# Macaron transformer block: causal multi-head attention between two routed expert feed-forwards

A Trainium2 kernel in raw Bass, and a series of changes to it. Each change is traced through the code, then its result is given.

The kernel processes 16 chunks of 512 tokens, each through a routed feed-forward, causal attention over 16 heads, and a second routed feed-forward. Every engine walks the same list `steps(c)` for c from -2 to 17, with c from 2 to 13 in a hardware loop that takes two chunks a trip, and runs only the branches that belong to it. TensorE fills `up_ps`, `down_ps`, `score_ps`, `o_ps` and one `shared_ps` that many steps use in turn; ScalarE and VectorE drain them, GpSimd works on results in SBUF, and the sync engine moves data through DRAM. Counting semaphores order the engines: most waits compare a semaphore with a number computed from the chunk, head or expert. `shared_filled` and `shared_emptied` pass `shared_ps` from one step in `SHARED` to the next.

## The inputs

The reference program's inputs, by name, type and shape:

~~~text
L0_attn_x: float32 [32, 256, 128]
L0_attn_Wq: float32 [128, 128]
L0_attn_bq: float32 [128]
L0_attn_Wk: float32 [128, 128]
L0_attn_bk: float32 [128]
L0_attn_Wv: float32 [128, 128]
L0_attn_bv: float32 [128]
L0_attn_Wo: float32 [128, 128]
L0_attn_bo: float32 [128]
L0_ffn_Wr: float32 [128, 8]
L0_ffn_br: float32 [8]
L0_ffn_W1: float32 [8, 128, 256]
L0_ffn_b1: float32 [8, 256]
L0_ffn_W2: float32 [8, 256, 128]
L0_ffn_b2: float32 [8, 128]
~~~

## The kernel

This version passes the check below. Parts that the changes do not touch are left out, as marked.

~~~python
import concourse.bass as bass
from concourse import mybir
from contextlib import ExitStack
F32 = mybir.dt.float32
F32R = mybir.dt.float32r
BF16 = mybir.dt.bfloat16
ALU = mybir.AluOpType
ACT = mybir.ActivationFunctionType
AX = mybir.AxisListType
P = 128
D = 128
T = 256
B = 32
CH = 512
TT = CH // P
NC = B * T // CH
H, HD = 16, 8
E, HID = 8, 256
EPS = 1e-5
QSCALE = 1.0 / float(HD) ** 0.5
PIECES = 6
ROWS_QK = PIECES * HD
ROWS_A = ROWS_QK + 2
ROWS_B = ROWS_A + 3
HSLOT = 16
LOOP_FROM, LOOP_TO = 2, 14
def call_ff1(k):
    return k if k < 2 else 2 * k - 2
def call_ff2(k):
    return 2 * k + 3 if k < NC - 2 else 16 + k
def steps(c):
    def there(k):
        return 0 <= k < NC
    att_b = {19: [0], 20: [1], 21: [2], 22: [3, 4], 23: [5], 24: [6], 25: [7, 8], 26: [9], 27: [10],
# ... lines 35 to 38 left out
    for k in range(32):
# ... lines 40 to 59 left out
        if there(c - 1):
            if k == 1:
                out.append(("pv", c - 1, 3))
                out.append(("seed_x2", c - 1))
            if 3 <= k <= 6:
                out.append(("normalise", c - 1, k - 3))
            if k == 7:
                out.append(("transpose_o", c - 1))
            if k == 8:
                out.append(("project_o", c - 1))
                out.append(("ln_stats", 2, c - 1))
            if k == 9:
                out.append(("ln_apply", 2, c - 1))
            if k == 10:
                out.append(("transpose_x", 2, c - 1))
            if k == 11:
                out.append(("route", 2, c - 1))
            if k == 13:
                out.append(("transpose_g", 2, c - 1))
            if k == 14:
                out.append(("bias_down", 2, c - 1))
        if there(c) and k == 16:
            out.append(("split_max", c))
        if there(c) and k == 17:
            out.append(("send_max", c))
        if there(c + 1):
            if k == 18:
                out.append(("ln_stats", 0, c + 1))
            if k == 19:
                out.append(("ln_apply", 0, c + 1))
            if k == 20:
                out.append(("transpose_x", 0, c + 1))
            if k == 21:
                out.append(("project_q", c + 1))
            if k == 22:
                out.append(("project_k", c + 1))
            if k == 23:
                out.append(("project_v", c + 1))
        if there(c + 2):
            if k == 24:
                out.append(("ln_stats", 1, c + 2))
            if k == 25:
                out.append(("ln_apply", 1, c + 2))
            if k == 26:
                out.append(("transpose_x", 1, c + 2))
            if k == 27:
                out.append(("route", 1, c + 2))
            if k == 29:
                out.append(("transpose_g", 1, c + 2))
            if k == 30:
                out.append(("bias_down", 1, c + 2))
    return out
SHARED = ("normalise", "transpose_o", "project_o", "transpose_x", "route", "transpose_g", "bias_down",
          "send_max", "project_q", "project_k", "project_v")
SHARED_AT = {s: n for n, s in enumerate(s for c in range(-2, NC + 2) for s in steps(c) if s[0] in SHARED)}
def macaron_kernel(nc, x, wq, bq, wk, bk, wv, bv, wo, bo, wr, br, w1, b1, w2, b2,
# ... lines 116 to 118 left out
    with ExitStack() as ctx:
        def sb(name, shape, dt=F32):
            return ctx.enter_context(nc.sbuf_tensor(name, shape, dt))
        def sem(name):
            return ctx.enter_context(nc.semaphore(name))
# ... lines 124 to 192 left out
        up_ps = ctx.enter_context(nc.psum_tensor("up_ps", [P, 2, CH], F32))
        down_ps = ctx.enter_context(nc.psum_tensor("down_ps", [P, 2, TT, D], F32))
        score_ps = ctx.enter_context(nc.psum_tensor("score_ps", [P, 2, CH], F32))
        o_ps = ctx.enter_context(nc.psum_tensor("o_ps", [P, CH], F32))
        shared_ps = ctx.enter_context(nc.psum_tensor("shared_ps", [P, CH], F32))
# ... lines 198 to 219 left out
        ksplit = sem("ksplit")
        qk_out = sem("qk_out")
        qk_in = sem("qk_in")
        max_filled = sem("max_filled")
        max_taken = sem("max_taken")
        max_step = sem("max_step")
        max_in = sem("max_in")
        exp_filled = sem("exp_filled")
        exp_done = sem("exp_done")
        pv_filled = sem("pv_filled")
        o_copied = sem("o_copied")
        rec_done = sem("rec_done")
        held = sem("held")
        x2_seeded = sem("x2_seeded")
        LOADS = 26
        GATE_STEPS, SPLIT_STEPS, MAX_STEPS = 10, 4, 5
        block = ctx.enter_context(nc.Block())
        class Phase:
            def __init__(self, c, i=None):
                self.c, self.i = c, i
            def count(self, f):
                if self.i is None:
                    return f(0)
                return f(0) + self.i * (f(2) - f(0))
        def phases(eng, body):
            for c in range(-2, LOOP_FROM):
                body(Phase(c))
            with eng.Fori(0, (LOOP_TO - LOOP_FROM) // 2) as i:
                for c in range(LOOP_FROM, LOOP_FROM + 2):
                    body(Phase(c, i))
            for c in range(LOOP_TO, NC + 2):
                body(Phase(c))
        def shared_count(ph, s):
            def f(o):
                at = s[:-1] + (s[-1] + o,) if s[0] in ("transpose_x", "route", "transpose_g", "bias_down", "transpose_o",
                                                       "project_o", "send_max", "project_q", "project_k",
                                                       "project_v") else (s[0], s[1] + o, s[2])
                return SHARED_AT[at] + 1
            return ph.count(f)
        def call(which, k):
            return call_ff1(k) if which == 1 else call_ff2(k)
        def hold(eng):
            eng.sem_inc(held, 1)
        def ln_count(ph, which, k, per):
            return ph.count(lambda o: per * (k + o if which == 0 else call(which, k + o)))
        @block.sync
        def _(sp):
            for dst, src in ((w1_f[:, :], w1), (w2_sb[:, :, :, :], w2), (b1_sb[:, :], b1), (b2_sb[:, :], b2),
                             (wr_sb[:, :], wr), (br_bc[:, :], br.partition_broadcast(P)),
                             (wqk_f[:, 0, :], wq), (wqk_f[:, 1, :], wk), (wv_sb[:, :], wv), (wo_sb[:, :], wo),
                             (bq_sb[:, :], bq), (bk_sb[:, :], bk), (bv_bc[:, :], bv.partition_broadcast(P)),
                             (bo_bc[:, :], bo.partition_broadcast(P)), (id_f[:, :], ident), (id_b[:, :], ident_b),
                             (mask_sb[:, :], mask_b), (tri_sb[:, :, :].rearrange("p e f -> p (e f)"),
                                                       tri.partition_broadcast(P))):
                sp.dma_start(dst, src).then_inc(loaded, 16)
            for st, rows in ((q_st, qrows), (k_st, krows)):
                sp.dma_start(st[0][ROWS_QK:64, :, :], rows).then_inc(loaded, 16)
            for st, rows in ((q_st, qrows), (k_st, krows)):
                for i, a in ((0, 1), (1, 0), (1, 1)):
                    sp.dma_start(st[i][64 * a + ROWS_QK:64 * a + 64, :, :], rows).then_inc(loaded, 16)
            for k in range(2):
                sp.dma_start(x_in[:, k, :, :], x_v[k]).then_inc(x_loaded[k], 16)
            def body(ph):
                for s in steps(ph.c):
                    if s[0] == "load_x":
                        k = s[1]
                        sp.wait_ge(shared_emptied, shared_count(ph, ("bias_down", 1, k - 2)))
                        hold(sp)
                        sp.dma_start(x_in[:, k % 2, :, :], x_v[ph.count(lambda o: k + o)])\
                            .then_inc(x_loaded[k % 2], 16)
                    if s[0] == "store":
                        k = s[1]
                        sp.wait_ge(down_added, ph.count(lambda o: 16 * call_ff2(k + o) + 16))
                        hold(sp)
                        sp.dma_start(out_v[ph.count(lambda o: k + o)], y_out[:, k % 2, :, :])\
                            .then_inc(out_stored[k % 2], 16)
                    if s[0] == "send_max":
                        c = s[1]
                        sp.wait_ge(shared_emptied, shared_count(ph, s))
                        hold(sp)
                        for a in range(2):
                            for piece in range(3):
                                row = 64 * a + ROWS_A + piece
                                src = piece * H + a * (H // 2)
                                sp.dma_start(q_st[c % 2][row:row + 1, :, :], mx_t[src:src + H // 2, :])\
                                    .then_inc(max_in, 16)
                    if s[0] == "project_v":
                        c = s[1]
                        sp.wait_ge(qsplit, ph.count(lambda o: SPLIT_STEPS * (c + o + 1)))
                        hold(sp)
                        for z, part, dup in ((zq, q_part, False), (zk, k_part, True)):
                            if dup:
                                sp.wait_ge(ksplit, ph.count(lambda o: SPLIT_STEPS * (c + o + 1)))
                                hold(sp)
                                src = (part[:, 0:1, :].broadcast_to([P, 3, CH]),
                                       part[:, 1:2, :].broadcast_to([P, 2, CH]), part[:, 2:3, :])
                            else:
                                src = (part[:, 0:3, :], part[:, 0:2, :], part[:, 0:1, :])
                            for (r0, r1), sr in zip(((0, 3), (3, 5), (5, 6)), src):
                                sp.dma_start(z[c % 2, :, r0:r1, :], sr).then_inc(qk_out, 16)
                        sp.wait_ge(qk_out, ph.count(lambda o: 96 * (c + o + 1)))
                        hold(sp)
                        if c >= 2:
                            sp.wait_ge(exp_filled, ph.count(lambda o: H * (c + o - 1)))
                            hold(sp)
                        for z, st in ((zq, q_st), (zk, k_st)):
                            zr = z[c % 2].rearrange("(t a d) r n -> a (d r) t n", a=2, d=HD)
                            for a in range(2):
                                sp.dma_start(st[c % 2][64 * a:64 * a + ROWS_QK, :, :], zr[a]).then_inc(qk_in, 16)
            phases(sp, body)
            for k in range(2):
                sp.wait_ge(out_stored[k], 16 * NC // 2)
        @block.gpsimd
        def _(pool):
            for st in v_st:
                nc.gpsimd.memset(st[:, :, :, :], 0.0)
            nc.gpsimd.memset(minus_half[:, :], -0.5).then_inc(cleared, 1)
            pool.wait_ge(cleared, 1)
            for st in v_st:
                last = nc.gpsimd.memset(st[:, :, :, HD:HD + 1], 1.0)
            last.then_inc(cleared, 1)
            pool.wait_ge(loaded, 16 * LOADS)
            def body(ph):
                for s in steps(ph.c):
                    if s[0] == "ln_stats":
                        which, k = s[1], s[2]
                        m = min(which, 1)
                        pool.wait_ge(moments_done[m], ln_count(ph, which, k, TT) + TT)
                        hold(pool)
                        nc.gpsimd.tensor_scalar(var_eps[:, m, :], mv[:, m, :, 1], EPS, None, ALU.add)\
                            .then_inc(var_done[m], 1)
                        pool.wait_ge(var_done[m], ln_count(ph, which, k, 1) + 1)
                        nc.gpsimd.tensor_tensor(rstd[:, m, :], var_eps[:, m, :], minus_half[:, :], ALU.pow)\
                            .then_inc(rstd_done[m], 1)
                    if s[0] == "seed_x2":
                        c = s[1]
                        pool.wait_ge(down_added, ph.count(lambda o: 16 * call_ff1(c + o) + 16))
                        if c >= 2:
                            pool.wait_ge(shared_emptied, shared_count(ph, ("bias_down", 2, c - 2)))
                        nc.gpsimd.tensor_tensor(x2[:, c % 2, :, :], x1[:, c % 2, :, :],
                                                bo_bc[:, :].unsqueeze(1).broadcast_to([P, TT, D]), ALU.add)\
                            .then_inc(x2_seeded, 1)
                    if s[0] == "project_k":
                        c = s[1]
                        def step(n):
                            return ph.count(lambda o: SPLIT_STEPS * (c + o) + n)
                        pool.wait_ge(shared_emptied, shared_count(ph, s))
                        if c >= 1:
                            pool.wait_ge(qk_out, ph.count(lambda o: 96 * (c + o)))
                        hold(pool)
                        nc.gpsimd.tensor_copy(k_part[:, 0, :], k_f[:, :]).then_inc(ksplit, 1)
                        pool.wait_ge(ksplit, step(1))
                        nc.gpsimd.tensor_tensor(k_rest[:, :], k_f[:, :], k_part[:, 0, :], ALU.subtract)\
                            .then_inc(ksplit, 1)
                        pool.wait_ge(ksplit, step(2))
                        hold(pool)
                        nc.gpsimd.tensor_copy(k_part[:, 1, :], k_rest[:, :]).then_inc(ksplit, 1)
                        pool.wait_ge(ksplit, step(3))
                        nc.gpsimd.tensor_tensor(k_part[:, 2, :], k_rest[:, :], k_part[:, 1, :], ALU.subtract)\
                            .then_inc(ksplit, 1)
            phases(pool, body)
        @block.scalar
        def _(act):
            act.wait_ge(loaded, 16 * LOADS)
            act.wait_ge(weights_split, 5)
            def body(ph):
                for s in steps(ph.c):
                    if s[0] == "up":
                        which, k, t = s[1:]
                        tile = ph.count(lambda o: HSLOT * call(which, k + o) + t)
                        act.wait_ge(up_filled, tile + 1)
                        if HSLOT * call(which, k) + t >= 4:
# ... lines 392 to 394 left out
                    if s[0] == "score_exp":
# ... lines 396 to 399 left out
                        nc.scalar.activation(prob[:, h % 8, :, :, :].rearrange("p b s n -> p b (s n)"),
                                             score_ps[:, :, 0:3 * P], ACT.Exp).then_inc(exp_done, 1)
                    if s[0] == "pv":
                        c, g = s[1], s[2]
# ... lines 404 to 407 left out
                    if s[0] == "transpose_x":
# ... lines 409 to 414 left out
                        elif call(which, k) >= 1:
                            act.wait_ge(xsplit[1], ph.count(lambda o: 2 * call(which, k + o)))
                        nc.scalar.activation(xt[:, m, :], shared_ps[:, :], ACT.Copy).then_inc(shared_emptied, 1)
                    if s[0] == "route":
                        which, k = s[1], s[2]
                        act.wait_ge(gate_step, ph.count(lambda o: GATE_STEPS * call(which, k + o) + 2))
                        nc.scalar.activation(expd[:, :, :], below[:, :, :], ACT.Exp).then_inc(gate_exp, 1)
                    if s[0] == "transpose_g":
# ... lines 423 to 450 left out
        def _(dve):
            dve.wait_ge(loaded, 16 * LOADS)
            w1_hi_f, w1_hi_r = w1_hi[:, :].bitcast(F32), w1_hi[:, :]
            nc.vector.tensor_copy(w1_hi_r, w1_f[:, :]).then_inc(weights_split, 1)
# ... lines 455 to 460 left out
            def body(ph):
                for s in steps(ph.c):
                    if s[0] == "down":
# ... lines 464 to 466 left out
                        acc = x1 if which == 1 else y_out
                        at = ph.count(lambda o: HSLOT * call(which, k + o) + t)
                        dve.wait_ge(down_filled, at + 1)
                        if e >= 1:
                            dve.wait_ge(down_added, at - 1)
                        elif half == 0:
                            dve.wait_ge(shared_emptied, shared_count(ph, ("bias_down", which, k)))
                        for tt in (2 * half, 2 * half + 1):
                            last = nc.vector.scalar_tensor_tensor(
                                out=acc[:, k % 2, tt, :], in0=down_ps[:, half, tt % 2, :],
                                scalar=gates[:, n % 2, tt, e:e + 1], in1=acc[:, k % 2, tt, :],
                                op0=ALU.mult, op1=ALU.add)
                        last.then_inc(down_added, 1)
                    if s[0] == "ln_stats":
                        which, k = s[1], s[2]
                        m = min(which, 1)
                        src = (x1, x_in, x2)[which]
                        if which == 0:
                            dve.wait_ge(down_added, ph.count(lambda o: 16 * call_ff1(k + o) + 16))
                        elif which == 1:
                            dve.wait_ge(x_loaded[k % 2], ph.count(lambda o: 16 * ((k + o) // 2 + 1)))
                        else:
                            dve.wait_ge(shared_emptied, shared_count(ph, ("project_o", k)))
                        for tt in range(TT):
                            nc.vector.bn_stats(stats[:, m, tt, :], src[:, k % 2, tt, :]).then_inc(stats_done[m], 1)
                        dve.wait_ge(stats_done[m], ln_count(ph, which, k, TT) + TT)
                        first = k == 0 and which < 2
                        if not first:
                            dve.wait_ge(rstd_done[m], ln_count(ph, which, k, 1))
                        hold(dve)
                        for tt in range(TT):
                            nc.vector.bn_aggr(mv[:, m, tt, :], stats[:, m, tt, :]).then_inc(moments_done[m], 1)
                    if s[0] == "ln_apply":
                        which, k = s[1], s[2]
                        m = min(which, 1)
                        src = (x1, x_in, x2)[which]
                        dve.wait_ge(rstd_done[m], ln_count(ph, which, k, 1) + 1)
                        dve.wait_ge(moments_done[m], ln_count(ph, which, k, TT) + TT)
                        if which == 0 and k >= 1:
                            dve.wait_ge(shared_filled, shared_count(ph, ("transpose_x", 0, k - 1)))
                        elif which == 2 or which == 1 and k >= 1:
                            dve.wait_ge(xsplit[1], ph.count(lambda o: 2 * call(which, k + o)))
                        for tt in range(TT):
                            nc.vector.tensor_scalar(xn[:, m, tt, :], src[:, k % 2, tt, :], mv[:, m, tt, 0:1],
                                                    rstd[:, m, tt:tt + 1], ALU.subtract, ALU.mult)\
                                .then_inc(xn_done[m], 1)
                    if s[0] == "transpose_x":
                        which, k = s[1], s[2]
                        m = min(which, 1)
                        dve.wait_ge(shared_emptied, shared_count(ph, s))
                        if which == 0:
# ... lines 518 to 520 left out
                        else:
                            n = call(which, k)
                            hi, lo = xf_hi[:, n % 2, :], xf_lo[:, n % 2, :]
                            if n >= 2:
                                dve.wait_ge(up_filled, ph.count(lambda o: HSLOT * (call(which, k + o) - 1)))
                        nc.vector.tensor_copy(hi, xt[:, m, :]).then_inc(xsplit[m], 1)
                        dve.wait_ge(xsplit[m], ln_count(ph, which, k, 2) + 1)
                        nc.vector.tensor_tensor(lo, xt[:, m, :], hi.bitcast(F32), ALU.subtract)\
                            .then_inc(xsplit[m], 1)
                    if s[0] == "route":
                        which, k = s[1], s[2]
                        n = call(which, k)
                        def step(j):
                            dve.wait_ge(gate_step, ph.count(lambda o: GATE_STEPS * call(which, k + o) + j))
                        dve.wait_ge(shared_filled, shared_count(ph, s))
                        if n >= 1:
                            dve.wait_ge(gate_exp, ph.count(lambda o: call(which, k + o)))
                        nc.vector.tensor_tensor(logit[:, :, :],
                                                shared_ps[:, 0:TT * E].rearrange("p (t e) -> p t e", e=E),
# ... lines 540 to 562 left out
                        step(7)
                        dve.wait_ge(gate_exp, ph.count(lambda o: call(which, k + o) + 1))
                        nc.vector.scalar_tensor_tensor(out=chosen[:, :, :], in0=rank[:, :, :], scalar=1.5,
                                                       in1=expd[:, :, :], op0=ALU.is_lt, op1=ALU.mult)\
# ... lines 567 to 589 left out
                        def step(j):
                            dve.wait_ge(qsplit, ph.count(lambda o: SPLIT_STEPS * (c + o) + j))
# ... lines 592 to 615 left out
                        last.then_inc(shared_emptied, 1)
                    if s[0] == "score_max":
                        c, h = s[1], s[2]
                        dve.wait_ge(max_filled, ph.count(lambda o: H * (c + o) + h + 1))
                        if c >= 1 and h == 0:
                            dve.wait_ge(max_step, ph.count(lambda o: MAX_STEPS * (c + o - 1) + 1))
                        nc.vector.tensor_reduce(out=mx[:, 1::2, h], in_=score_ps[:, :, P:3 * P], op=ALU.max, axis=AX.X)
                        nc.vector.tensor_reduce(out=mx[:, 0::2, h], in_=score_ps[:, :, 0:P], op=ALU.max, axis=AX.X)\
                            .then_inc(max_taken, 1)
                    if s[0] == "split_max":
                        c = s[1]
                        def step(j):
                            dve.wait_ge(max_step, ph.count(lambda o: MAX_STEPS * (c + o) + j))
                        dve.wait_ge(max_taken, ph.count(lambda o: H * (c + o) + H))
                        flat = neg_mx[:, :, :, :].rearrange("p t a h -> p t (a h)")
                        rest = mx_rest[:, :].rearrange("p (t h) -> p t h", h=H)
                        nc.vector.tensor_scalar(neg_mx[:, :, :, :],
                                                mx[:, :, :].rearrange("p t (h a) -> p t a h", a=2), -1.0, None,
                                                ALU.mult).then_inc(max_step, 1)
                        step(1)
                        if c >= 1:
                            dve.wait_ge(shared_filled, shared_count(ph, ("send_max", c - 1)))
                        nc.vector.tensor_copy(mx_part[:, :, 0, :], flat).then_inc(max_step, 1)
                        step(2)
# ... lines 640 to 656 left out
                    if s[0] == "project_o":
# ... lines 658 to 660 left out
                        nc.vector.tensor_tensor(x2[:, c % 2, :, :], shared_ps[:, :].rearrange("p (t d) -> p t d", d=D),
                                                x2[:, c % 2, :, :], ALU.add).then_inc(shared_emptied, 1)
            phases(dve, body)
        @block.tensor
        def _(pe):
            pe.wait_ge(loaded, 16 * LOADS)
            pe.wait_ge(weights_split, 5)
            mm, tr = nc.tensor.matmul, nc.tensor.transpose
            def three(out, hi, lo, x_hi, x_lo):
                mm(out, hi, x_hi, start=True, stop=False)
                mm(out, hi, x_lo, start=False, stop=False)
                return mm(out, lo, x_hi, start=False, stop=True)
            def body(ph):
                for s in steps(ph.c):
                    if s[0] in SHARED and SHARED_AT[s] > 0:
                        pe.wait_ge(shared_emptied, shared_count(ph, s) - 1)
                    if s[0] == "up":
                        which, k, t = s[1:]
                        n = call(which, k)
                        tile = ph.count(lambda o: HSLOT * call(which, k + o) + t)
                        if t == 0:
                            pe.wait_ge(xsplit[1], ph.count(lambda o: 2 * call(which, k + o) + 2))
                        if HSLOT * n + t >= 2:
                            pe.wait_ge(up_relued, tile - 1)
                        w = slice(t * P, (t + 1) * P)
                        three(up_ps[:, t % 2, :], w1_hi[:, w], w1_lo[:, w], xf_hi[:, n % 2, :], xf_lo[:, n % 2, :])\
                            .then_inc(up_filled, 1)
                    if s[0] == "down":
                        which, k, t = s[1:]
                        e, half = t // 2, t % 2
                        at = ph.count(lambda o: HSLOT * call(which, k + o) + t)
                        if half == 0:
                            pe.wait_ge(up_relued, at + 2)
                        if HSLOT * call(which, k) + t >= 2:
                            pe.wait_ge(down_added, at - 1)
                        for tt in (2 * half, 2 * half + 1):
                            for j in range(2):
                                last = mm(down_ps[:, half, tt % 2, :], hid[:, (2 * e + j) % 4, tt * P:(tt + 1) * P],
                                          w2_sb[:, e, j, :], start=j == 0, stop=j == 1)
                        last.then_inc(down_filled, 1)
                    if s[0] == "transpose_x":
                        which, k = s[1], s[2]
                        m = min(which, 1)
                        pe.wait_ge(xn_done[m], ln_count(ph, which, k, TT) + TT)
                        for tt in range(TT):
                            last = tr(shared_ps[:, tt * P:(tt + 1) * P], xn[:, m, tt, :], id_f[:, :])
                        last.then_inc(shared_filled, 1)
                    if s[0] == "route":
                        pe.wait_ge(shared_emptied, shared_count(ph, ("transpose_x", s[1], s[2])))
                        for tt in range(TT):
                            last = mm(shared_ps[:, tt * E:(tt + 1) * E], xt[:, 1, tt * P:(tt + 1) * P], wr_sb[:, :],
                                      start=True, stop=True)
                        last.then_inc(shared_filled, 1)
                    if s[0] == "transpose_g":
                        which, k = s[1], s[2]
                        n = call(which, k)
                        pe.wait_ge(gates_done, ph.count(lambda o: call(which, k + o) + 1))
                        hold(pe)
                        for tt in range(TT):
# ... lines 720 to 726 left out
                    if s[0] in ("project_q", "project_k"):
                        c, j = s[1], int(s[0] == "project_k")
                        pe.wait_ge(xsplit[0], ph.count(lambda o: 2 * (c + o) + 2))
                        three(shared_ps[:, :], wqk_hi[:, j, :], wqk_lo[:, j, :], xa_hi[:, :], xa_lo[:, :])\
                            .then_inc(shared_filled, 1)
# ... lines 732 to 736 left out
                    if s[0] == "score_max":
                        c, h = s[1], s[2]
                        if h == 0:
                            pe.wait_ge(qk_in, ph.count(lambda o: 64 * (c + o + 1)))
                            if c >= 1:
                                pe.wait_ge(exp_done, ph.count(lambda o: H * (c + o)))
                        else:
                            pe.wait_ge(max_taken, ph.count(lambda o: H * (c + o) + h))
                        rows = slice(64 * (h % 2), 64 * (h % 2) + ROWS_A)
                        q, k = q_st[c % 2], k_st[c % 2]
# ... lines 747 to 754 left out
                    if s[0] == "send_max":
                        c = s[1]
                        pe.wait_ge(max_step, ph.count(lambda o: MAX_STEPS * (c + o + 1)))
                        hold(pe)
                        for tt in range(TT):
                            last = tr(shared_bf[0:3 * H, tt * P:(tt + 1) * P], mx_part[:, tt, :, :], id_b[:, :])
                        last.then_inc(shared_filled, 1)
                    if s[0] == "score_exp":
                        c, h = s[1], s[2]
                        if h == 0:
                            pe.wait_ge(max_in, ph.count(lambda o: 96 * (c + o + 1)))
                            pe.wait_ge(max_taken, ph.count(lambda o: H * (c + o) + H))
                        else:
                            pe.wait_ge(exp_done, ph.count(lambda o: H * (c + o) + h))
                        rows = slice(64 * (h % 2), 64 * (h % 2) + ROWS_B)
                        q, k = q_st[c % 2], k_st[c % 2]
                        for b in range(2):
                            for j, cols in ((0, slice(0, 2 * P)), (1, slice(2 * P, 3 * P))):
                                mm(score_ps[:, b, cols], k[rows, h // 2, b * T + j * P:b * T + (j + 1) * P],
                                   q[rows, h // 2, b * T + j * P:(b + 1) * T], start=True, stop=False)
                                last = mm(score_ps[:, b, cols.start:cols.start + P], mask_sb[:, :], id_b[:, :],
                                          start=False, stop=True)
                        last.then_inc(exp_filled, 1)
                    if s[0] == "pv":
                        c, g = s[1], s[2]
                        pe.wait_ge(exp_done, ph.count(lambda o: H * (c + o) + 4 * g + 4))
                        if 4 * c + g >= 1:
                            pe.wait_ge(o_copied, ph.count(lambda o: 4 * (c + o) + g))
                        for b in range(2):
                            for j in range(2):
                                for hh in range(4):
                                    h = 4 * g + hh
                                    p = prob[:, h % 8, b, 0:2, :] if j == 0 else prob[:, h % 8, b, 2:3, :]
                                    last = mm(o_ps[32 * hh:32 * hh + 32, b * T + j * P:(b + 1) * T],
                                              v_st[c % 2][:, 2 * b + j, h, :], p, start=j == 0, stop=j == 1)
                        last.then_inc(pv_filled, 1)
                    if s[0] == "normalise":
                        c, tt = s[1], s[2]
                        if tt == 0:
                            pe.wait_ge(o_copied, ph.count(lambda o: 4 * (c + o) + 4))
                        for g in range(4):
                            last = tr(shared_ps[:, g * P:(g + 1) * P], o_t[:, g, tt * P:(tt + 1) * P], id_f[:, :])
# ... lines 797 to 807 left out
def kernel(L0_attn_x, L0_attn_Wq, L0_attn_bq, L0_attn_Wk, L0_attn_bk, L0_attn_Wv, L0_attn_bv, L0_attn_Wo,
# ... lines 809 to 831 left out
    pos = np.tile(np.arange(T, dtype=np.float32), 2)
# ... lines 833 to 839 left out
    for name, arr in a.items():
        arrays[name + "_dram"] = arr
        args.append(nc.dram_tensor(name + "_dram", arr.shape, mybir.dt.from_np(arr.dtype), kind="ExternalInput").ap())
    for name in ("zq", "zk"):
        args.append(nc.dram_tensor(name, [2, P, PIECES, CH], BF16, kind="Internal").ap())
    args.append(nc.dram_tensor("out_dram", [B * T, D], F32, kind="ExternalOutput").ap())
# ... lines 846 to 849 left out
~~~

## The check

Each version is built for the chip and then run in the instruction-level simulator with its race detector on. The run must end, and the outputs must be finite and agree with the reference within bounds. A version can fail by a data race (a PSUM bank conflict among them), a semaphore race, a deadlock, NaN or inf, wrong values, a read of memory that it has not written, or a refusal by the build. The simulator fills memory that was never written with NaN and refuses most reads of bytes that still belong to an earlier tile.

## Change 1, to the kernel above

~~~diff
--- before.py
+++ after.py
@@ -67,9 +67,7 @@
                 out.append(("transpose_o", c - 1))
             if k == 8:
                 out.append(("project_o", c - 1))
-                out.append(("ln_stats", 2, c - 1))
-            if k == 9:
-                out.append(("ln_apply", 2, c - 1))
+                out.append(("ln", 2, c - 1))
             if k == 10:
                 out.append(("transpose_x", 2, c - 1))
             if k == 11:
@@ -79,14 +77,10 @@
             if k == 14:
                 out.append(("bias_down", 2, c - 1))
         if there(c) and k == 16:
-            out.append(("split_max", c))
-        if there(c) and k == 17:
             out.append(("send_max", c))
         if there(c + 1):
             if k == 18:
-                out.append(("ln_stats", 0, c + 1))
-            if k == 19:
-                out.append(("ln_apply", 0, c + 1))
+                out.append(("ln", 0, c + 1))
             if k == 20:
                 out.append(("transpose_x", 0, c + 1))
             if k == 21:
@@ -97,9 +91,7 @@
                 out.append(("project_v", c + 1))
         if there(c + 2):
             if k == 24:
-                out.append(("ln_stats", 1, c + 2))
-            if k == 25:
-                out.append(("ln_apply", 1, c + 2))
+                out.append(("ln", 1, c + 2))
             if k == 26:
                 out.append(("transpose_x", 1, c + 2))
             if k == 27:
@@ -226,6 +218,7 @@
         max_in = sem("max_in")
         exp_filled = sem("exp_filled")
         exp_done = sem("exp_done")
+        causal_done = sem("causal_done")
         pv_filled = sem("pv_filled")
         o_copied = sem("o_copied")
         rec_done = sem("rec_done")
@@ -341,7 +334,7 @@
             pool.wait_ge(loaded, 16 * LOADS)
             def body(ph):
                 for s in steps(ph.c):
-                    if s[0] == "ln_stats":
+                    if s[0] == "ln":
                         which, k = s[1], s[2]
                         m = min(which, 1)
                         pool.wait_ge(moments_done[m], ln_count(ph, which, k, TT) + TT)
@@ -377,6 +370,15 @@
                         pool.wait_ge(ksplit, step(3))
                         nc.gpsimd.tensor_tensor(k_part[:, 2, :], k_rest[:, :], k_part[:, 1, :], ALU.subtract)\
                             .then_inc(ksplit, 1)
+                    if s[0] == "score_exp":
+                        c, h = s[1], s[2]
+                        pool.wait_ge(exp_done, ph.count(lambda o: H * (c + o) + h + 1))
+                        hold(pool)
+                        for seg in (0, 2):
+                            diag = prob[:, h % 8, :, seg, :]
+                            last = nc.gpsimd.affine_select(out=diag, in_=diag, compare_op=ALU.is_ge, fill=0.0, base=0,
+                                                           pattern=[[0, 2], [1, P]], channel_multiplier=-1)
+                        last.then_inc(causal_done, 1)
             phases(pool, body)
         @block.scalar
         def _(act):
@@ -473,11 +475,11 @@
                             dve.wait_ge(shared_emptied, shared_count(ph, ("bias_down", which, k)))
                         for tt in (2 * half, 2 * half + 1):
                             last = nc.vector.scalar_tensor_tensor(
-                                out=acc[:, k % 2, tt, :], in0=down_ps[:, half, tt % 2, :],
+                                out=acc[:, k % 2, tt, :], in0=down_ps[:, e % 2, tt, :],
                                 scalar=gates[:, n % 2, tt, e:e + 1], in1=acc[:, k % 2, tt, :],
                                 op0=ALU.mult, op1=ALU.add)
                         last.then_inc(down_added, 1)
-                    if s[0] == "ln_stats":
+                    if s[0] == "ln":
                         which, k = s[1], s[2]
                         m = min(which, 1)
                         src = (x1, x_in, x2)[which]
@@ -496,15 +498,11 @@
                         hold(dve)
                         for tt in range(TT):
                             nc.vector.bn_aggr(mv[:, m, tt, :], stats[:, m, tt, :]).then_inc(moments_done[m], 1)
-                    if s[0] == "ln_apply":
-                        which, k = s[1], s[2]
-                        m = min(which, 1)
-                        src = (x1, x_in, x2)[which]
                         dve.wait_ge(rstd_done[m], ln_count(ph, which, k, 1) + 1)
                         dve.wait_ge(moments_done[m], ln_count(ph, which, k, TT) + TT)
                         if which == 0 and k >= 1:
                             dve.wait_ge(shared_filled, shared_count(ph, ("transpose_x", 0, k - 1)))
-                        elif which == 2 or which == 1 and k >= 1:
+                        elif which > 0 and not first:
                             dve.wait_ge(xsplit[1], ph.count(lambda o: 2 * call(which, k + o)))
                         for tt in range(TT):
                             nc.vector.tensor_scalar(xn[:, m, tt, :], src[:, k % 2, tt, :], mv[:, m, tt, 0:1],
@@ -622,7 +620,7 @@
                         nc.vector.tensor_reduce(out=mx[:, 1::2, h], in_=score_ps[:, :, P:3 * P], op=ALU.max, axis=AX.X)
                         nc.vector.tensor_reduce(out=mx[:, 0::2, h], in_=score_ps[:, :, 0:P], op=ALU.max, axis=AX.X)\
                             .then_inc(max_taken, 1)
-                    if s[0] == "split_max":
+                    if s[0] == "send_max":
                         c = s[1]
                         def step(j):
                             dve.wait_ge(max_step, ph.count(lambda o: MAX_STEPS * (c + o) + j))
@@ -691,11 +689,11 @@
                         at = ph.count(lambda o: HSLOT * call(which, k + o) + t)
                         if half == 0:
                             pe.wait_ge(up_relued, at + 2)
-                        if HSLOT * call(which, k) + t >= 2:
-                            pe.wait_ge(down_added, at - 1)
+                            if HSLOT * call(which, k) + t >= 4:
+                                pe.wait_ge(down_added, at - 2)
                         for tt in (2 * half, 2 * half + 1):
                             for j in range(2):
-                                last = mm(down_ps[:, half, tt % 2, :], hid[:, (2 * e + j) % 4, tt * P:(tt + 1) * P],
+                                last = mm(down_ps[:, e % 2, tt, :], hid[:, (2 * e + j) % 4, tt * P:(tt + 1) * P],
                                           w2_sb[:, e, j, :], start=j == 0, stop=j == 1)
                         last.then_inc(down_filled, 1)
                     if s[0] == "transpose_x":
~~~

The change merges the layer-norm and max steps, adds a GpSimd `affine_select` on `prob` that signals `causal_done`, and indexes `down_ps` by expert parity with one `down_added` wait per expert. Two things are to be checked: whether each `down_ps` region is drained before the matmuls for expert `e + 2` overwrite it, and whether every `pv` read of `prob` is ordered against the `affine_select` writes.

`down_ps` is `[P, 2, TT, D]` in fp32, so its second index steps 4 × 128 × 4 = 2048 bytes, one PSUM bank. Expert `e` uses slots `t = 2e` and `2e + 1` and fills bank `e % 2`. At the first slot of expert `e + 2`, `at - 2` counts both halves of expert `e`, so those bytes are drained. `pv` is left as it was: it waits on `exp_done` for `4 * g + 4` heads of the chunk, and the change adds no wait on `causal_done`, so its reads are not ordered after the selects. That is a race too, but a later one: a chunk's attention starts from its `ln`, which waits for all 16 `down_added` of the chunk's first feed-forward.

What breaks first lies inside one expert. DVE reads `tt` 0 and 1 once `down_filled` reaches `at + 1`, which only the first half supplies. Both PE waits of the `down` branch now stand under `if half == 0:`, so PE runs on into half 1 and writes `tt` 2 and 3 of the same bank. In call 0, expert 0, DVE may read `down_ps[:, 0, 0, :]` while PE writes `down_ps[:, 0, 3, :]`. The Trainium skill, "PSUM — Partial Sum Buffer", states that two engines in one bank and quadrant collide even on disjoint columns.

Verdict: it fails with a data race.

Result: the version failed with a data race.

~~~text
PsumBankConflict: PSUM bank conflict (core 0): DVE READ(down_ps) and the earlier PE WRITE(down_ps) both use PSUM bank 2, partitions 0-31, and nothing orders them: the earlier instruction is PE instruction #36 and engine DVE is only synchronized with PE instructions through #29. Two engines may not access one 2048-byte PSUM bank within the same 32-partition quadrant at the same time, reads included and whether or not their bytes overlap (here partitions 0-127 on PE and 0-127 on DVE): the bank is one single-ported RAM per partition and the hardware does not arbitrate. On trn2 the NEFF runs to completion and NRT reports TRAINIUM_NC_ERROR_TYPE_PSUM_COLLISION (NRT_EXEC_COMPLETED_WITH_ERR, code 1004), a colliding read can return corrupted data and a colliding Activation or DVE write is mostly dropped; measured for every pairing of a PE write, an Activation read or write and a DVE read or write in one block, clean across quadrants and across banks. Order the two with a semaphore wait, or put them on different banks. (neuron-cc's scheduler fences such pairs, in a pass concourse does not run; Tile serializes the accesses to each PSUM bank.)
[cut]
~~~

## Change 2, to the kernel above

~~~diff
--- before.py
+++ after.py
@@ -67,9 +67,7 @@
                 out.append(("transpose_o", c - 1))
             if k == 8:
                 out.append(("project_o", c - 1))
-                out.append(("ln_stats", 2, c - 1))
-            if k == 9:
-                out.append(("ln_apply", 2, c - 1))
+                out.append(("ln", 2, c - 1))
             if k == 10:
                 out.append(("transpose_x", 2, c - 1))
             if k == 11:
@@ -79,14 +77,10 @@
             if k == 14:
                 out.append(("bias_down", 2, c - 1))
         if there(c) and k == 16:
-            out.append(("split_max", c))
-        if there(c) and k == 17:
             out.append(("send_max", c))
         if there(c + 1):
             if k == 18:
-                out.append(("ln_stats", 0, c + 1))
-            if k == 19:
-                out.append(("ln_apply", 0, c + 1))
+                out.append(("ln", 0, c + 1))
             if k == 20:
                 out.append(("transpose_x", 0, c + 1))
             if k == 21:
@@ -97,9 +91,7 @@
                 out.append(("project_v", c + 1))
         if there(c + 2):
             if k == 24:
-                out.append(("ln_stats", 1, c + 2))
-            if k == 25:
-                out.append(("ln_apply", 1, c + 2))
+                out.append(("ln", 1, c + 2))
             if k == 26:
                 out.append(("transpose_x", 1, c + 2))
             if k == 27:
@@ -259,7 +251,7 @@
         def call(which, k):
             return call_ff1(k) if which == 1 else call_ff2(k)
         def hold(eng):
-            eng.sem_inc(held, 1)
+            eng.wait_ge(loaded, 16 * LOADS)
         def ln_count(ph, which, k, per):
             return ph.count(lambda o: per * (k + o if which == 0 else call(which, k + o)))
         @block.sync
@@ -296,7 +288,6 @@
                     if s[0] == "send_max":
                         c = s[1]
                         sp.wait_ge(shared_emptied, shared_count(ph, s))
-                        hold(sp)
                         for a in range(2):
                             for piece in range(3):
                                 row = 64 * a + ROWS_A + piece
@@ -341,7 +332,7 @@
             pool.wait_ge(loaded, 16 * LOADS)
             def body(ph):
                 for s in steps(ph.c):
-                    if s[0] == "ln_stats":
+                    if s[0] == "ln":
                         which, k = s[1], s[2]
                         m = min(which, 1)
                         pool.wait_ge(moments_done[m], ln_count(ph, which, k, TT) + TT)
@@ -477,7 +468,7 @@
                                 scalar=gates[:, n % 2, tt, e:e + 1], in1=acc[:, k % 2, tt, :],
                                 op0=ALU.mult, op1=ALU.add)
                         last.then_inc(down_added, 1)
-                    if s[0] == "ln_stats":
+                    if s[0] == "ln":
                         which, k = s[1], s[2]
                         m = min(which, 1)
                         src = (x1, x_in, x2)[which]
@@ -496,15 +487,11 @@
                         hold(dve)
                         for tt in range(TT):
                             nc.vector.bn_aggr(mv[:, m, tt, :], stats[:, m, tt, :]).then_inc(moments_done[m], 1)
-                    if s[0] == "ln_apply":
-                        which, k = s[1], s[2]
-                        m = min(which, 1)
-                        src = (x1, x_in, x2)[which]
                         dve.wait_ge(rstd_done[m], ln_count(ph, which, k, 1) + 1)
                         dve.wait_ge(moments_done[m], ln_count(ph, which, k, TT) + TT)
                         if which == 0 and k >= 1:
                             dve.wait_ge(shared_filled, shared_count(ph, ("transpose_x", 0, k - 1)))
-                        elif which == 2 or which == 1 and k >= 1:
+                        elif which > 0 and not first:
                             dve.wait_ge(xsplit[1], ph.count(lambda o: 2 * call(which, k + o)))
                         for tt in range(TT):
                             nc.vector.tensor_scalar(xn[:, m, tt, :], src[:, k % 2, tt, :], mv[:, m, tt, 0:1],
@@ -622,7 +609,7 @@
                         nc.vector.tensor_reduce(out=mx[:, 1::2, h], in_=score_ps[:, :, P:3 * P], op=ALU.max, axis=AX.X)
                         nc.vector.tensor_reduce(out=mx[:, 0::2, h], in_=score_ps[:, :, 0:P], op=ALU.max, axis=AX.X)\
                             .then_inc(max_taken, 1)
-                    if s[0] == "split_max":
+                    if s[0] == "send_max":
                         c = s[1]
                         def step(j):
                             dve.wait_ge(max_step, ph.count(lambda o: MAX_STEPS * (c + o) + j))
~~~

The change merges the layer-norm steps and the `split_max`/`send_max` steps, makes `hold` a wait on `loaded` instead of an increment of `held`, and drops the `hold` in the sync engine's `send_max`. Two things are to be checked: whether all six `mx_t` DMAs stay behind the `shared_emptied` wait, and whether the merged `ln` step's waits on `rstd_done` and `xsplit` can be met in every engine's order.

After `sp.wait_ge(shared_emptied, shared_count(ph, s))` the sync queue holds 2 × 3 = 6 `dma_start` calls. The Trainium skill, "DMA: Bandwidth & Descriptors", puts semaphore waits on the issuing sequencer, before dispatch, so none of the six is issued early. `hold` now asks for `loaded` at 16 × 26 = 416; the sync engine issues 18 + 2 + 6 = 26 loads of 16 before `phases(sp, body)`, so that wait is always met.

`steps` emits `"ln"`, and the Pool and DVE branches both test for `"ln"`. DVE signals four `moments_done` from `bn_aggr` before it waits for this step's `rstd_done`; Pool needs those four, computes `var_eps` and the power, and adds one to `rstd_done`. The chain runs DVE, Pool, DVE without a circle, and Pool's waits in `seed_x2` and `project_k` name the same or earlier list steps. In the merged `send_max`, DVE raises `max_step` in the list step in which PE waits for it, after `max_taken` from its own `score_max` steps, which `split_max` at the same `k` already needed.

The `xsplit[1]` wait asks for 2 per earlier call. Those come from DVE's own `transpose_x` steps at `k` 10 and 26, each ahead of the next `ln` at 24 or 8. `which > 0 and not first` selects the same cases as the old condition.

Verdict: it passes the check.

Result: the version passed the check.

## Change 3, on top of change 2

~~~diff
--- before.py
+++ after.py
@@ -218,6 +218,7 @@
         max_in = sem("max_in")
         exp_filled = sem("exp_filled")
         exp_done = sem("exp_done")
+        causal_done = sem("causal_done")
         pv_filled = sem("pv_filled")
         o_copied = sem("o_copied")
         rec_done = sem("rec_done")
@@ -251,7 +252,7 @@
         def call(which, k):
             return call_ff1(k) if which == 1 else call_ff2(k)
         def hold(eng):
-            eng.wait_ge(loaded, 16 * LOADS)
+            eng.sem_inc(held, 1)
         def ln_count(ph, which, k, per):
             return ph.count(lambda o: per * (k + o if which == 0 else call(which, k + o)))
         @block.sync
@@ -288,6 +289,7 @@
                     if s[0] == "send_max":
                         c = s[1]
                         sp.wait_ge(shared_emptied, shared_count(ph, s))
+                        hold(sp)
                         for a in range(2):
                             for piece in range(3):
                                 row = 64 * a + ROWS_A + piece
@@ -368,6 +370,15 @@
                         pool.wait_ge(ksplit, step(3))
                         nc.gpsimd.tensor_tensor(k_part[:, 2, :], k_rest[:, :], k_part[:, 1, :], ALU.subtract)\
                             .then_inc(ksplit, 1)
+                    if s[0] == "score_exp":
+                        c, h = s[1], s[2]
+                        pool.wait_ge(exp_done, ph.count(lambda o: H * (c + o) + h + 1))
+                        hold(pool)
+                        for seg in (0, 2):
+                            diag = prob[:, h % 8, :, seg, :]
+                            last = nc.gpsimd.affine_select(out=diag, in_=diag, compare_op=ALU.is_ge, fill=0.0, base=0,
+                                                           pattern=[[0, 2], [1, P]], channel_multiplier=-1)
+                        last.then_inc(causal_done, 1)
             phases(pool, body)
         @block.scalar
         def _(act):
@@ -764,7 +775,7 @@
                         last.then_inc(exp_filled, 1)
                     if s[0] == "pv":
                         c, g = s[1], s[2]
-                        pe.wait_ge(exp_done, ph.count(lambda o: H * (c + o) + 4 * g + 4))
+                        pe.wait_ge(causal_done, ph.count(lambda o: H * (c + o) + 4 * g + 4))
                         if 4 * c + g >= 1:
                             pe.wait_ge(o_copied, ph.count(lambda o: 4 * (c + o) + g))
                         for b in range(2):
~~~

The change returns `hold` to incrementing `held`, restores it in `send_max`, adds a GpSimd `affine_select` on the diagonal segments of `prob`, and makes `pv` wait on `causal_done` instead of `exp_done`. Two things are to be checked: whether the `causal_done` count in `pv` covers all four heads of its group, and whether GpSimd can reach each `score_exp` step without waiting on work behind that `pv`.

Pool raises `causal_done` once per `score_exp` step, on the second select, so 16 times a chunk. `pv` asks for `H * (c + o) + 4 * g + 4`, which takes in heads `4 * g` to `4 * g + 3`. The Trainium skill, "GPSIMD Engine Reference", says an instruction completes when all eight cores are done and that each core finishes its share of one before starting the next, so the segment 2 signal also covers segment 0. Pool selects head `h` only after `exp_done` reaches `h + 1` within the chunk, so segment 1, which only `Exp` writes, is covered too. The version it starts from must already keep the next `Exp` on a slot behind the `pv` that reads it; since that `pv` now follows the selects, the next `Exp` follows them as well.

Pool's `score_exp` wait needs the `Exp` of the same head. The version it starts from already made `pv` wait for those four exponentials, so they cannot lie behind it. PE's own `score_exp` waits on `max_in`, `max_taken` or `exp_done`, never on `causal_done`. Pool's other waits in the list name its own `var_done` and `ksplit`, or signals of the same or earlier list steps: `moments_done` in `ln`, `shared_emptied` and the previous chunk's `qk_out` in `project_k`, `down_added` and `shared_emptied` in `seed_x2`. `hold` only increments and cannot block, so no circle forms.

Verdict: it passes the check.

Result: the version passed the check.
